# A change to a kernel

A Trainium2 kernel in raw Bass. Each change is traced through the code before it is run; then its result is given, and at the end why.

## The inputs

From the reference program:

~~~python
kernel_name = 'mk_xattn_ffn_d1_seqx_r4_51f25f'
~~~

The reference program's inputs, by name, type and shape:

~~~text
x: float32 [4, 512, 512]
itok_BxS_13_99985: int32 [4, 512]
ctx_2048: float32 [4, 512, 512]
L0_ffn_router_w: float32 [8, 512]
L0_ffn_wg: float32 [8, 512, 512]
L0_ffn_wu: float32 [8, 512, 512]
L0_ffn_wd: float32 [8, 512, 512]
~~~

## The kernel

This version passes the check below. Parts that the changes do not touch are left out, as marked.

~~~python
from contextlib import ExitStack
import concourse.bass as bass
from concourse import mybir
ALU = mybir.AluOpType
ACT = mybir.ActivationFunctionType
X = mybir.AxisListType.X
F32 = mybir.dt.float32
F32R = mybir.dt.float32r
BF16 = mybir.dt.bfloat16
F16 = mybir.dt.float16
I16 = mybir.dt.int16
I32 = mybir.dt.int32
U32 = mybir.dt.uint32
P = 128
N = 2048
D = 512
K = D // P
TILES = N // P
E1, E2 = 4, 8
B1 = TILES + E1 - 1
B2 = TILES + E2 - 1
# ... lines 22 to 24 left out
QMAX = 127.0
CAP = N + P
FILLER_BLOCK = E2 * CAP
SCRATCH_ROWS = FILLER_BLOCK + P
# ... lines 29 to 34 stand in the diff
DVE_COLS = 512
# ... lines 36 to 48 stand in the diff
EXTRA_CUTS = (0, 704, 1376, 2048)
SCALE_PIECES = len(EXTRA_CUTS) - 1
FIRST_PIECE = (3, 11)
EXTRA_SUMS = {FIRST_PIECE[i] + j: (i, j) for i in range(2) for j in range(SUM_PIECES)}
# ... lines 53 to 56 left out
def moe_program(nc, x_in, tokens_in, ctx_in, router_in, weights_in, out):
    with ExitStack() as whole:
        stack = [whole]
        def sb(name, shape, dt):
            return stack[-1].enter_context(nc.sbuf_tensor(name, shape, dt))
        def sem(name):
            return whole.enter_context(nc.semaphore(name))
        x1_rows = nc.dram_tensor("x1_rows", [SCRATCH_ROWS, ROW], F32).ap()
        bank = [whole.enter_context(nc.psum_tensor(f"bank{i}", [P, D], F32)) for i in range(8)]
# ... lines 66 to 72 left out
        row = [sb(f"row{i}", [P, ROW], F32) for i in range(ROWS)]
        squares = sb("squares", [P, D], F32)
        x1T = sb("x1T", [P, D], F32)
        filler = sb("filler", [P, ROW], F32)
        ident = sb("ident", [P, P], F32)
        ident16 = sb("ident16", [P, P], BF16)
        before = sb("before", [P, P], F32)
# ... lines 80 to 85 left out
        iota = sb("iota", [P, P], F32)
# ... lines 87 to 89 left out
        token1 = sb("token1", [P, TILES], F32)
# ... lines 91 to 95 left out
        earlier = sb("earlier", [P, E1 * TILES], F32)
# ... lines 97 to 119 left out
        ln2 = [sb(f"ln2_{i}", [P, 5], F32) for i in range(2)]
# ... lines 121 to 126 left out
        ebase16 = sb("ebase16", [P, E2], BF16)
        early_full = sb("early_full", [P, E2], I32)
        expert_block = sb("expert_block", [P, E2], F32)
# ... lines 130 to 132 left out
        taken_full_ends = sb("taken_full_ends", [P, 3 * E2], I32)
        late_first = sb("late_first", [P, RUNS], F32)
        early_reached, late_reached = sb("early_reached", [P, E2 + 2], F32), sb("late_reached", [P, RUNS + 2], F32)
        early_delta, late_delta = sb("early_delta", [P, E2 + 2], F32), sb("late_delta", [P, RUNS + 2], F32)
        expert_step = sb("expert_step", [P, RUNS], F32)
        in_run = [sb(f"in_run{i}", [P, RUNS], F32) for i in range(2)]
        picked = [sb(f"picked{i}", [P, RUNS + 2], F32) for i in range(2)]
# ... lines 140 to 150 stand in the diff
        fac = [sb(f"fac{i}", [P, 3], F32) for i in range(2)]
        with ExitStack() as inner:
            stack.append(inner)
            h = sb("h", [P, D], F32)
# ... lines 155 to 180 left out
        def cols_of(slots, col, n=1):
            if slots[0] < EARLY:
                tile, first = staged[slots[0] // 3], slots[0] % 3
            else:
                tile, first = late_rows, slots[0] - EARLY
            if len(slots) == 1:
                return tile[:, first * ROW + col:first * ROW + col + n]
            three = tile[:, first * ROW:(first + len(slots)) * ROW].rearrange("p (s c) -> p s c", c=ROW)
            return three[:, :, col:col + n]
        hT_ps, pT_ps, x1T_ps, y_ps = bank[0], bank[1], bank[2], bank[3]
        a_ps = [bank[4], bank[5]]
        counts_ps, mean_ps, logits_ps = bank[6][:, 0:E2], bank[6], bank[7]
        tT_ps = bank[0][:, 0:D // 2].bitcast(BF16)
# ... lines 194 to 200 stand in the diff
        iota_read, part_made = sem("iota_read"), sem("part_made")
        consts_ready = sem("consts_ready")
        ctx_in_sem = [sem(f"ctx_in{e}") for e in range(E1)]
        ctx_hi_ready, ctx_lo_ready = sem("ctx_hi_ready"), sem("ctx_lo_ready")
        router_sum_ready, router_mean_ready, centred = (
            sem(n) for n in ("router_sum_ready", "router_mean_ready", "centred"))
        sorting, sort_pe, placing = sem("sorting"), sem("sort_pe"), sem("placing")
        hot_ready, pool_hot_ready = sem("hot_ready"), sem("pool_hot_ready")
        flagged, blocks_hot_ready, pool_hi_ready = sem("flagged"), sem("blocks_hot_ready"), sem("pool_hi_ready")
        table_read, sorted1, experts1_ready, tables1_ready, gathering = (
            sem(n) for n in ("table_read", "sorted1", "experts1_ready", "tables1_ready", "gathering"))
        staged_in = [sem(f"staged_in{i}") for i in range(2)]
        staged_early_in = [sem(f"staged_early_in{i}") for i in range(2)]
        abs_ready, mean_ready, w_mean_ready, w_scale_ready = (
            sem(n) for n in ("abs_ready", "mean_ready", "w_mean_ready", "w_scale_ready"))
        dve_part, act_part, cut_ready = sem("dve_part"), sem("act_part"), sem("cut_ready")
        extra_in, extra_abs_ready, extra_total_ready, extra_mean_ready, extra_scale_ready, extra_part = (
            sem(n) for n in ("extra_in", "extra_abs_ready", "extra_total_ready", "extra_mean_ready", "extra_scale_ready",
                             "extra_part"))
        x_in_sem = [sem(f"x_in{i}") for i in range(RING)]
        stats_ready, moments_ready, var_ready, rstd1_ready = (
            sem(n) for n in ("stats_ready", "moments_ready", "var_ready", "rstd1_ready"))
        h_ready, hT_ready, hT_hi_ready, hT_lo_ready = (sem(n) for n in ("h_ready", "hT_ready", "hT_hi_ready", "hT_lo_ready"))
        a_ready, sil_ready, p_ready = (sem(n) for n in ("a_ready", "sil_ready", "p_ready"))
        pT_ready, pT_hi_ready, pT_lo_ready = (sem(n) for n in ("pT_ready", "pT_hi_ready", "pT_lo_ready"))
        y_ready, x1_ready, mean2_ready, norm2 = (sem(n) for n in ("y_ready", "x1_ready", "mean2_ready", "norm2"))
        squares_ready, largest_ready = sem("squares_ready"), sem("largest_ready")
        x1T_ready, x1T_copied, logits_ready = (sem(n) for n in ("x1T_ready", "x1T_copied", "logits_ready"))
        best_ready, choice_ready, onehot_ready = sem("best_ready"), sem("choice_ready"), sem("onehot_ready")
# ... lines 230 to 240 stand in the diff
            sem(n) for n in ("prod_ready", "amax_ready", "inv_ready", "r_scale_ready", "out_scale_ready"))
        r8_ready, rT_ps_ready, rT_ready = (sem(n) for n in ("r8_ready", "rT_ps_ready", "rT_ready"))
        d_ready, out_ready, out_done = sem("d_ready"), sem("out_ready"), sem("out_done")
        POOL_TILES = 3
        def landed(b):
# ... lines 246 to 251 stand in the diff
            sp.dma_start(token_ids[:, :], tokens_in).then_inc(token_in, 16)
            sp.dma_start(router[:, :], router_in).then_inc(router_landed, 16)
            def load_context(e):
                sp.dma_start(ctx_raw[e], ctx_in[e]).then_inc(ctx_in_sem[e], 16)
            def load_weights(i):
                if i in (2, 3):
                    sp.dma_start(staged_of(i), weights_in[ORDER[i]]).then_inc(staged_early_in[i - 2], 16)
                    return
                if i >= 4:
                    last = i - 4 if i < 6 else i - 2
                    sp.wait_ge(dve_part, last + 1)
                    sp.wait_ge(act_part, last + 1)
                sp.dma_start(staged_of(i), weights_in[ORDER[i]]).then_inc(staged_in[i % 2], 16)
# ... lines 265 to 268 left out
            sp.wait_ge(gathering, 2)
            load_context(2)
            load_weights(2)
            load_weights(3)
            load_context(3)
            for i in range(4, len(ORDER)):
                load_weights(i)
# ... lines 276 to 281 stand in the diff
                if i == FIRST_PIECE[1] + ABOVE + 1:
                    sp.wait_ge(extra_part, SCALE_PIECES)
                    sp.dma_start(extra, weights_in[EXTRA[1]]).then_inc(extra_in, 16)
            def load(s):
                first = sp.value_load(base[s >= EARLY][s:s + 1, 0:1], min_val=0, max_val=SCRATCH_ROWS - P)
                sp.dma_start(cols_of([s], 0, ROW), x1_rows[bass.ds(first, P)]).then_inc(x1_in[s], 16)
            sp.wait_ge(slots_ready, 1)
            for b in range(EARLY_AFTER - ROWS + 1, EARLY_AFTER + 1):
                sp.wait_ge(row_out[b % ROWS], landed(b))
            for s in range(EARLY):
                if s % 3 == 0:
# ... lines 293 to 315 stand in the diff
            pool.iota(iota_i[:, :], [[1, P]], base=0, channel_multiplier=0).then_inc(made, 1)
            pool.iota(token1_i[:, :], [[P, TILES]], base=1, channel_multiplier=1).then_inc(made, 1)
            pool.memset(ones_wide, 1.0).then_inc(made, 1)
            pool.memset(before[:, :], 0.0).then_inc(made, 1)
            pool.memset(ones[:, :], 1.0).then_inc(made, 1)
            pool.wait_ge(made, 4)
            pool.affine_select(before[:, :], before[:, :], [[-1, P]], ALU.is_ge, 1.0, base=0,
                               channel_multiplier=1).then_inc(made, 1)
            pool.memset(ident[:, :], 0.0).then_inc(made, 1)
            pool.wait_ge(made, 7)
            pool.affine_select(ident[:, :], ident[:, :], [[-1, P]], ALU.not_equal, 1.0, base=0,
                               channel_multiplier=1).then_inc(made, 1)
            pool.memset(half_powers[:, :], -0.5).then_inc(made, 1)
            pool.memset(minus_one[:, :], -1.0).then_inc(made, 1)
            pool.memset(expert_step[:, :], 1.0).then_inc(made, 1)
            pool.memset(filler[:, :], 1.0).then_inc(made, 1)
            pool.wait_ge(made, 11)
            pool.memset(expert_step[:, 0:1], 0.0).then_inc(made, 1)
            pool.memset(expert_step[:, E2:E2 + 1], 1.0 - E2).then_inc(made, 1)
            pool.memset(expert_step[:, 2 * E2:], 0.0).then_inc(made, 1)
            pool.memset(early_first[:, 0:1], 0.0).then_inc(made, 1)
            pool.memset(late_first[:, 0:1], float(EARLY)).then_inc(made, 1)
            for runs, reached, delta in ((E2, early_reached, early_delta), (RUNS, late_reached, late_delta)):
# ... lines 339 to 346 stand in the diff
            pool.wait_ge(iota_read, 1)
            pool.memset(part_of_block, 1.0 / P).then_inc(part_made, 1)
            pool.wait_ge(placing, 1)
            wide = [P, TILES, B1]
# ... lines 351 to 379 left out
            def quantising(b):
                deviation_of(b)
                steps_of(b)
            def deviation_of(b):
                if not 0 <= b < B1:
                    return
                s, r = ln2[b % 2], row[b % ROWS]
                pool.wait_ge(squares_ready, b + 1)
# ... lines 388 to 393 stand in the diff
                pool.wait_ge(norm2, 7 * b + 1)
                pool.wait_ge(largest_ready, b + 1)
                pool.tensor_tensor(r[:, RSTD:INV + 1], s[:, 2:4], half_powers[:, :], ALU.pow).then_inc(norm2, 1)
# ... lines 397 to 404 stand in the diff
                pool.tensor_scalar(r[:, CUBE:CUBE + 1], s[:, 4:5], s[:, 4:5], s[:, 4:5],
                                   ALU.mult, ALU.mult).then_inc(norm2, 1)
            def place(b):
                if not 0 <= b < B1:
                    return
                if b >= ROWS:
                    pool.wait_ge(row_out[b % ROWS], landed(b - ROWS))
# ... lines 412 to 414 left out
            def store(b):
                if not 0 <= b < B1:
                    return
                pool.wait_ge(store_at_ready, b + 1)
                pool.wait_ge(norm2, 7 * b + 7)
                pool.indirect_dma_start(x1_rows, bass.IndirectOffsetOnAxis(ap=store_at[b % ROWS][:, :], axis=0),
                                        row[b % ROWS][:, :], None, bounds_check=SCRATCH_ROWS - 1, oob_is_err=False)\
                    .then_inc(row_out[b % ROWS], 16)
# ... lines 423 to 446 left out
            def factors_of(group):
                slots = list(GROUPS[group])
                few = slice(slots[0], slots[-1] + 1)
                late = slots[0] >= EARLY
                first, n = (EARLY, B2 - EARLY) if late else (0, EARLY)
                gu, gud = (by_slot[late][:, i * n + slots[0] - first:i * n + slots[-1] + 1 - first, None] for i in (0, 1))
# ... lines 453 to 479 stand in the diff
                    output_scale(u - 1)
                if 0 <= u - 4 < B2:
                    scatter(u - 4)
                for group in range(1, len(GROUPS)):
                    if u == GROUPS[group][0] - 1:
                        factors_of(group)
            pool.wait_ge(out_done, 16 * B2)
        @block.scalar
        def _(act):
# ... lines 489 to 536 left out
            def square(b):
# ... lines 538 to 542 left out
                nc.scalar.activation(squares[:, :], row[b % ROWS][:, 0:D], ACT.Square,
                                     bias=row[b % ROWS][:, NEG:NEG + 1],
                                     accum_out=ln2[b % 2][:, 1:2]).then_inc(squares_ready, 1)
# ... lines 546 to 595 left out
            def copy_by_slot(late):
                act.wait_ge(blocks_ready, late + 1)
                nc.scalar.activation(by_slot[late][:, :], by_slot_ps[late], ACT.Copy).then_inc(by_slot_ready, 1)
# ... lines 599 to 647 left out
            relu_square(1)
            quantise_prod(0)
            evict_tT(3)
            for u in range(2, STEPS):
# ... lines 652 to 658 stand in the diff
        @block.vector
        def _(dve):
            chain = sem("chain")
            count = [0]
# ... lines 663 to 666 left out
            dve.wait_ge(made, 2)
# ... lines 668 to 673 left out
            for e in range(1, E1):
                last = dve.tensor_scalar(at_least[:, e * TILES:(e + 1) * TILES], token_ids[:, :],
# ... lines 676 to 682 left out
            dve.wait_ge(made, 3)
            dve.tensor_tensor_scan(scan[:, :], ones_wide, member[:, :], 0.0, ALU.mult, ALU.add)
            link(dve.tensor_reduce(per_expert, m3, X, ALU.add))
            link(dve.tensor_tensor(earlier[:, :], scan[:, :], member[:, :], ALU.subtract))
            dve.sem_inc(sorting, 1)
            dve.wait_ge(router_landed, 16)
            dve.tensor_reduce(router_sum[:, :], router[:, :].rearrange("p (k e) -> p e k", k=K), X,
                              ALU.add).then_inc(router_sum_ready, 1)
# ... lines 691 to 697 stand in the diff
            link(dve.tensor_scalar(blocks, count_ps, 1.0 / P, 0.5 - 0.5 / P, ALU.max, ALU.add))
            link(dve.tensor_tensor(excess, blocks, count_ps, ALU.subtract))
            link(dve.tensor_tensor_scan(excess_sum, ones[:, 0:E1], excess, 0.0, ALU.mult, ALU.add))
            link(dve.tensor_tensor(lift, excess_sum, excess, ALU.subtract))
            wide = [P, E1, TILES]
            rank3 = bank[7][:, 0:E1 * TILES].rearrange("p (e t) -> p e t", e=E1)
# ... lines 704 to 711 left out
            wide = [P, TILES, B1]
            dve.tensor_tensor(block_hot, iota[:, None, 0:B1].to_broadcast(wide),
                              place_block[:, :, None].to_broadcast(wide), ALU.is_equal).then_inc(flagged, 1)
# ... lines 715 to 722 left out
            dve.tensor_scalar(gather1[:, :], table_ps, -1.0, 0.0, ALU.add, ALU.max).then_inc(sorted1, 1)
            wide = [P, B1, E1 - 1]
            started13 = started1[:, :].rearrange("p (b e) -> p b e", b=B1)
            link(dve.tensor_tensor(started13, iota[:, 0:B1, None].to_broadcast(wide),
                                   small[:, 4:5, 1:].to_broadcast(wide), ALU.is_ge))
            link(dve.tensor_reduce(expert1_f[:, :], started13, X, ALU.add))
            dve.tensor_copy(expert1[:, :], expert1_f[:, :]).then_inc(experts1_ready, 1)
            dve.tensor_scalar(pad1[:, :], table_ps, 0.0, BEYOND, ALU.is_equal, ALU.mult).then_inc(tables1_ready, 1)
# ... lines 731 to 737 stand in the diff
            dve.tensor_tensor(router3, router3, router_sum[:, None, :].to_broadcast([P, K, E2]),
                              ALU.subtract).then_inc(centred, 1)
            def low_half(e, part):
                first = part * K * D // 2
                cols = slice(e * K * D + first, e * K * D + first + K * D // 2)
                if part == 0:
                    dve.wait_ge(*((ctx_hi_ready, e + 1) if e < 2 else (pool_hi_ready, e - 1)))
                ins = dve.tensor_tensor(ctx_lo[:, cols], ctx_raw[e][:, first:first + K * D // 2],
# ... lines 746 to 753 left out
            def scale_of(i):
                m = ORDER[i]
                dve.wait_ge(w_mean_ready, i + 1)
                dve.reciprocal(w_scale[:, m:m + 1], w_mean[:, m:m + 1]).then_inc(w_scale_ready, 1)
# ... lines 758 to 771 left out
            def extra_total(x, i):
                dve.wait_ge(extra_abs_ready, SUM_PIECES * (x + 1))
                dve.tensor_reduce(abs_sum[:, 2 * i + 1:2 * i + 2], extra_sum[:, SUM_PIECES * x:SUM_PIECES * (x + 1)],
                                  X, ALU.add).then_inc(extra_total_ready, 1)
# ... lines 776 to 779 left out
            def extra_scale(x):
                m = EXTRA[x]
                dve.wait_ge(extra_mean_ready, x + 1)
                dve.reciprocal(w_scale[:, m:m + 1], w_mean[:, m:m + 1]).then_inc(extra_scale_ready, 1)
# ... lines 784 to 830 left out
            def residual(b):
# ... lines 832 to 834 left out
                if b >= 2:
                    dve.wait_ge(norm2, 7 * (b - 1))
                if b >= ROWS:
                    dve.wait_ge(row_out[b % ROWS], landed(b - ROWS))
                dve.scalar_tensor_tensor(row[b % ROWS][:, 0:D], y_ps[:, :], 1.0, x[b % RING], ALU.mult,
                                         ALU.add, accum_out=ln2[b % 2][:, 0:1]).then_inc(x1_ready, 1)
# ... lines 841 to 846 left out
            def largest(b):
# ... lines 848 to 850 left out
                dve.tensor_scalar(squares[:, :], squares[:, :], 0.0, 1e-37, ALU.max, ALU.max,
                                  accum_out=ln2[b % 2][:, 3:4]).then_inc(largest_ready, 1)
# ... lines 853 to 878 left out
            def next_link(ins):
                count[0] += 1
                ins.then_inc(chain, 1)
            def after_links():
                dve.wait_ge(chain, count[0])
            def slot_tables(late, runs, reached, first, delta):
                one, pick = in_run[late], picked[late]
                after_links()
# ... lines 887 to 904 stand in the diff
                after_links()
                dve.tensor_tensor_reduce(picked[late][:, 0:runs], one[:, 0:runs], gu_mean[:, 0:runs], 1.0, 0.0,
# ... lines 907 to 916 stand in the diff
            def early_slots():
                dve.wait_ge(counted, EARLY_AFTER + 1)
                next_link(dve.tensor_scalar(early_full[:, :], counts_ps, 1.0 / P, 0.5 / P - 0.5, ALU.mult, ALU.add))
                after_links()
                dve.sem_inc(counts_read, 1)
                dve.tensor_tensor(early_delta[:, 1:E2], expert_block[:, 1:], early_full[:, 0:E2 - 1], ALU.subtract)
# ... lines 923 to 932 left out
                next_link(dve.tensor_tensor(taken_full_ends[:, 0:E2], early_left[:, :], early_capped[:, 0:E2],
                                            ALU.subtract))
                yield
                after_links()
                next_link(dve.tensor_scalar(late_delta[:, 0:1], taken_full_ends[:, 0:1], -1.0 - EARLY, None, ALU.add))
                yield
# ... lines 939 to 945 stand in the diff
                after_links()
                dve.sem_inc(counts_read, 1)
                next_link(dve.tensor_tensor_scan(late_first[:, 1:], at[:, E2:], at[:, 0:2 * E2], float(EARLY),
                                                 ALU.add, ALU.subtract))
                dve.tensor_tensor(late_delta[:, 1:2 * E2], at[:, 1:2 * E2], at[:, E2:3 * E2 - 1], ALU.subtract)
                dve.tensor_scalar(late_delta[:, 2 * E2:RUNS], at[:, 3 * E2 - 1:], -1.0, float(FILLER_BLOCK // P),
# ... lines 952 to 955 left out
            def mean_products():
                means = w_mean[:, :].rearrange("p (e k) -> p k e", k=3)
                wide = [P, 2, E2]
                gu, gud = (m[:, 0:2 * E2].rearrange("p (r e) -> p r e", r=2) for m in (gu_mean, gud_mean))
# ... lines 960 to 971 left out
            def quantise(b):
                if not 0 <= b < B2:
                    return
                dve.wait_ge(x1_in[b], 16)
                if b >= 2:
                    dve.wait_ge(tT_ready, b - 1)
                else:
                    dve.wait_ge(hT_ready, B1)
                dve.tensor_scalar(t8[b % 2][:, :], cols_of([b], 0, D), cols_of([b], NEG), cols_of([b], SCALE),
                                  ALU.add, ALU.mult).then_inc(t8_ready, 1)
            def product_of(b):
                if not 0 <= b < B2:
                    return
                dve.wait_ge(u_ready, b + 1)
                dve.wait_ge(relu2_ready, b + 1)
                if b >= 2:
                    dve.wait_ge(r8_ready, b - 1)
                dve.tensor_tensor(prod[b % 2][:, :], u_ps[b % 2][:, :], relu2[:, :], ALU.mult)\
                    .then_inc(prod_ready, 1)
            def largest_product(b):
                if not 0 <= b < B2:
                    return
                dve.wait_ge(prod_ready, b + 1)
                if b >= 2:
                    dve.wait_ge(out_scale_ready, b - 1)
                f = fac[b % 2]
                dve.tensor_reduce(f[:, 0:1], prod[b % 2][:, :], X, ALU.max,
                                  apply_absolute_value=True).then_inc(amax_ready, 1)
            def product_scale(b):
                if not 0 <= b < B2:
                    return
# ... lines 1003 to 1012 stand in the diff
                dve.wait_ge(d_ready, b + 1)
                dve.wait_ge(out_scale_ready, b + 1)
                dve.scalar_tensor_tensor(cols_of([b], 0, D), down_bank(b)[:, :], out_scale[:, b:b + 1],
                                         cols_of([b], 0, D), ALU.mult, ALU.add).then_inc(out_ready, 1)
# ... lines 1017 to 1127 left out
            top_logits(B1 - 1)
            choice(B1 - 1)
            one_hot(B1 - 1)
            quantise(2)
# ... lines 1132 to 1156 stand in the diff
            pe.wait_ge(made, 6)
            pe.wait_ge(sorting, 1)
            width = E1 * TILES
            pe.matmul(bank[7][:, 0:width], before[:, :], member[:, :], start=True, stop=False)
            pe.matmul(bank[7][:, 0:width], ones[:, :], earlier[:, :], start=False, stop=True)
# ... lines 1162 to 1167 left out
            for i in range(TILES - POOL_TILES):
# ... lines 1169 to 1173 left out
                last = pe.matmul(bank[6][:, 0:B1], row_hot[:, POOL_TILES + i, :], block_hot[:, POOL_TILES + i, :],
                                 start=(i == 0), stop=(i == TILES - POOL_TILES - 1))
            last.then_inc(sort_pe, 1)
            pe.wait_ge(table_read, 1)
            pe.wait_ge(consts_ready, 1)
            pe.matmul(counts_ps, ones16[:, :], ebase16[:, :], start=True, stop=True)
            def transpose1(ps, src):
                for k in range(K):
                    last = pe.transpose(ps[:, k * P:(k + 1) * P], src[:, k * P:(k + 1) * P], ident[:, :])
                return last
            def product1(ps, hi, lo, e, b=None):
                pairs = [(hi, ctx_hi), (hi, ctx_lo), (lo, ctx_hi)]
                for n, (left, right) in enumerate(pairs):
# ... lines 1187 to 1192 left out
                    for k in range(K):
                        last = pe.matmul(ps[:, :], left[:, k * P:(k + 1) * P],
# ... lines 1195 to 1247 left out
            def transpose_x1(b):
# ... lines 1249 to 1253 left out
                transpose1(x1T_ps, row[b % ROWS]).then_inc(x1T_ready, 1)
            def logits(b):
# ... lines 1256 to 1260 left out
                for k in range(K):
                    last = pe.matmul(logits_ps[:, 0:E2], x1T[:, k * P:(k + 1) * P],
                                     router[:, k * E2:(k + 1) * E2], start=(k == 0), stop=(k == K - 1))
                last.then_inc(logits_ready, 1)
# ... lines 1265 to 1278 left out
            def transpose2(ps, src):
                for k in range(K):
                    last = pe.transpose(ps[:, k * P:(k + 1) * P], src[:, k * P:(k + 1) * P].bitcast(BF16),
                                        ident16[:, :])
                return last
            def product2(ps, left, e, kind):
                for k in range(K):
                    last = pe.matmul(ps[:, :], left[:, k * P:(k + 1) * P],
# ... lines 1287 to 1290 left out
            def load_ffn_expert(b):
                if not 0 <= b < B2:
                    return
                if b in (0, EARLY):
                    pe.wait_ge(experts2_ready, 1 if b < EARLY else 2)
                ffn_expert[b] = pe.value_load(expert2[b >= EARLY][b:b + 1, 0:1], min_val=0, max_val=E2 - 1)
            def spread_means(late):
                if late:
                    pe.wait_ge(counts_read, 2)
# ... lines 1300 to 1306 stand in the diff
                    return
# ... lines 1308 to 1313 stand in the diff
            def gate_product(b):
                if not 0 <= b < B2:
                    return
                pe.wait_ge(qT_ready, b + 1)
# ... lines 1318 to 1322 left out
                if b == 1:
                    pe.wait_ge(by_slot_ready, 1)
# ... lines 1325 to 1344 left out
            def down_product(b):
                if not 0 <= b < B2:
                    return
                pe.wait_ge(rT_ready, b + 1)
# ... lines 1349 to 1362 stand in the diff
                    pe.matmul(bank[3][:, :], iota16[:, :], iota16[:, None, :].to_broadcast([P, K, P]),
                              start=True, stop=True)
            sum_mean(0)
# ... lines 1366 to 1417 left out
            load_ffn_expert(3)
            transpose_r(0)
            for u in range(3, B2):
# ... lines 1421 to 1433 stand in the diff
def kernel(x, itok_BxS_13_99985, ctx_2048, L0_ffn_router_w, L0_ffn_wg, L0_ffn_wu, L0_ffn_wd):
    import numpy as np
    import concourse.bacc as bacc
# ... lines 1437 to 1456 left out
~~~

## The check

Each version is built for the chip and then run in the instruction-level simulator with its race detector on. The run must end, and the outputs must be finite and agree with the reference within bounds. A version can fail by a data race, a semaphore race, a deadlock, NaN or inf, wrong values, a read of memory that it has not written, or a refusal by the build. The simulator fills memory that was never written with NaN and refuses most reads of bytes that still belong to an earlier tile. The race detector takes semaphore waits and drains, with what follows from them, as order. Queue order serves between TensorE's matmuls and transposes, except in the row-tile case below; on another engine it does not order a compute instruction's write after an earlier compute instruction's read, whatever the distance. It also counts as data races, when nothing orders them, two engines on one PSUM bank and 32-partition quadrant, reads included; two matmuls from different row tiles of one tiling mode into one bank and quadrant; and two Pool instructions in which different Q7 cores both read or both write the same 16 partitions, the cores being counted from each operand's start partition. A wait on an engine's compute instruction covers its earlier compute instructions. Most reads of SBUF or PSUM bytes last written under another tensor's name are refused, padding included.

## Change 1, to the kernel above

~~~diff
--- before.py
+++ after.py
@@ -29,6 +29,7 @@
 ROW = D + 8
 RSTD, INV, SCALE, NEG, TOKEN, CUBE = range(D, D + 6)
 BEYOND = 1.0e9
+MASKED = 1 << 20
 EARLY, EARLY_AFTER = 5, 14
 FULL = 9
 RUNS = 2 * E2 + 1
@@ -36,13 +37,11 @@
 RING, ROWS = 5, 3
 WARM_UP = (4, 5, 4)
 TICKS, STEPS = B1 + 1, B2 + 5
-SIZES = 3
 GROUPS = [range(0, 3), range(3, EARLY), range(EARLY, FULL), range(9, 11), range(11, 15), range(15, 19), range(19, B2)]
 EXTRA = (21, 22)
 ORDER = [m for m in range(MATS) if m not in EXTRA]
 ABOVE = 2
 assert len(ORDER) == TICKS + ABOVE
-FIRST_FILLS = 2
 X_MATRIX = 19
 X_USERS = range(RING - 1, B1, RING)
 SUM_PIECES = 4
@@ -140,11 +139,13 @@
         slot_block = [sb(f"slot_block{i}", [P, 2], F32) for i in range(2)]
         base = [sb(f"base{i}", [P, 1], I32) for i in range(2)]
         expert2 = [sb(f"expert2_{i}", [P, 1], I32) for i in range(2)]
-        bound = sb("bound", [P, E2], I32)
+        run_last = sb("run_last", [P, RUNS], F32)
+        begins = sb("begins", [P, 1], F32)
         gu_mean, gud_mean = sb("gu_mean", [P, RUNS], F32), sb("gud_mean", [P, RUNS], F32)
-        slot_means = [sb(f"slot_means{i}", [P, 2], F32) for i in range(2)]
-        spread = sb("spread", [P, 2 * B2], F32)
-        by_slot = [sb("by_slot0", [P, 2 * EARLY], F32), sb("by_slot1", [P, 2 * (B2 - EARLY)], F32)]
+        slot_means = [sb("slot_means0", [P, 2], F32), sb("slot_means1", [P, 3], F32)]
+        spread = sb("spread", [P, 3 * (B2 - EARLY)], F32)
+        by_slot = [sb("by_slot0", [P, 2 * EARLY], F32), sb("by_slot1", [P, 3 * (B2 - EARLY)], F32)]
+        masked, late_token = sb("masked", [P, B2 - EARLY], I32), sb("late_token", [P, B2 - EARLY], I32)
         cap_scale, down_size = sb("cap_scale", [P, B2], F32), sb("down_size", [P, B2], F32)
         least_max = sb("least_max", [P, B2], F32)
         out_scale = sb("out_scale", [P, B2], F32)
@@ -194,7 +195,7 @@
         g_ps, u_ps = [bank[4], bank[3]], [bank[1], bank[2]]
         rT_ps, d_ps = bank[7][:, 0:D // 2].bitcast(BF16), [bank[5], bank[6]]
         router_ps = bank[4][:, 0:E2]
-        by_slot_ps = [bank[3][:, 0:2 * EARLY], bank[6][:, 256:256 + 2 * (B2 - EARLY)]]
+        by_slot_ps = [bank[3][:, 0:2 * EARLY], bank[0][:, 256:256 + 3 * (B2 - EARLY)]]
         def down_bank(b):
             return {B2 - 2: u_ps[1], B2 - 1: g_ps[1]}.get(b, d_ps[b % 2])
         made, token_in, router_landed = sem("made"), sem("token_in"), sem("router_landed")
@@ -230,11 +231,11 @@
         ranked, index_ready, counted, counts_read = (sem(n) for n in ("ranked", "index_ready", "counted", "counts_read"))
         store_at_ready = sem("store_at_ready")
         row_out = [sem(f"row_out{i}") for i in range(ROWS)]
-        filler_out, bound_ready, filled = sem("filler_out"), sem("bound_ready"), sem("filled")
+        filler_out, masked_ready, late_token_ready = (sem(n) for n in ("filler_out", "masked_ready", "late_token_ready"))
         slots_ready, experts2_ready, blocks_ready = (sem(n) for n in ("slots_ready", "experts2_ready", "blocks_ready"))
         spread_ready, by_slot_ready = sem("spread_ready"), sem("by_slot_ready")
         x1_in = [sem(f"x1_in{s}") for s in range(B2)]
-        sizes = sem("sizes")
+        first_sizes, sizes = sem("first_sizes"), sem("sizes")
         t8_ready, tT_ready, qT_ready = (sem(n) for n in ("t8_ready", "tT_ready", "qT_ready"))
         g_ready, u_ready, relu_ready, relu2_ready = (sem(n) for n in ("g_ready", "u_ready", "relu_ready", "relu2_ready"))
         prod_ready, amax_ready, inv_ready, r_scale_ready, out_scale_ready = (
@@ -246,6 +247,8 @@
             return 16 * (b // ROWS + 1)
         def group_of(s):
             return next(i for i, slots in enumerate(GROUPS) if s in slots)
+        def sizes_of(group):
+            return 3 * group
         block = whole.enter_context(nc.Block())
         @block.sync
         def _(sp):
@@ -276,6 +279,9 @@
                 if i == 5:
                     sp.wait_ge(made, 12)
                     sp.dma_start(x1_rows[FILLER_BLOCK:SCRATCH_ROWS], filler[:, :]).then_inc(filler_out, 16)
+                if i == 12:
+                    heads = x1_rows[0:FILLER_BLOCK].rearrange("(e c) w -> c e w", c=CAP)
+                    sp.dma_start(heads[0:P], filler[:, None, :].to_broadcast([P, E2, ROW])).then_inc(filler_out, 16)
                 if i == FIRST_PIECE[0] + ABOVE + 1:
                     sp.wait_ge(ctx_lo_ready, E1)
                     sp.dma_start(extra, weights_in[EXTRA[0]]).then_inc(extra_in, 16)
@@ -293,23 +299,12 @@
                     sp.wait_ge(dve_part, len(ORDER) - 1 + s // 3)
                     sp.wait_ge(act_part, len(ORDER) - 1 + s // 3)
                 load(s)
-            def fill(e):
-                last = sp.value_load(bound[0:1, e:e + 1], min_val=0, max_val=FILLER_BLOCK - P)
-                sp.dma_start(x1_rows[bass.ds(last, P)], filler[:, :]).then_inc(filled, 16)
-            sp.wait_ge(bound_ready, 1)
-            for e in range(FIRST_FILLS):
-                fill(e)
             sp.wait_ge(slots_ready, 2)
             for b in range(B1 - ROWS, B1):
                 sp.wait_ge(row_out[b % ROWS], landed(b))
             sp.wait_ge(y_ready, B1)
-            for s in range(EARLY, FULL):
-                load(s)
-            for e in range(FIRST_FILLS, E2):
-                fill(e)
-            sp.wait_ge(filled, E2 * 16)
-            sp.wait_ge(filler_out, 16)
-            for s in range(FULL, B2):
+            sp.wait_ge(filler_out, 32)
+            for s in range(EARLY, B2):
                 load(s)
         @block.gpsimd
         def _(pool):
@@ -339,8 +334,9 @@
                 pool.memset(reached[:, runs:runs + 1], 0.0).then_inc(made, 1)
                 pool.memset(delta[:, runs:runs + 1], 0.0).then_inc(made, 1)
                 pool.memset(delta[:, runs + 1:], 1.0).then_inc(made, 1)
-            pool.memset(early_delta[:, 0:1], -1.0).then_inc(made, 1)
+            pool.memset(early_delta[:, 0:1], 0.0).then_inc(made, 1)
             pool.memset(gu_mean[:, 2 * E2:], 1.0).then_inc(made, 1)
+            pool.memset(run_last[:, 2 * E2:], float(FILLER_BLOCK)).then_inc(made, 1)
             pool.memset(gud_mean[:, 2 * E2:], 1.0).then_inc(made, 1)
             for r in row:
                 pool.memset(r[:, CUBE + 1:], 0.0).then_inc(made, 1)
@@ -388,6 +384,10 @@
                 pool.tensor_scalar(s[:, 2:3], s[:, 1:2], 1e-10 / D, 1e-10 * EPS, ALU.mult, ALU.add).then_inc(norm2, 1)
                 pool.tensor_copy(r[:, TOKEN:TOKEN + 1].bitcast(I32), gather1[:, b:b + 1]).then_inc(norm2, 1)
             def steps_of(b):
+                roots_of(b)
+                ratio_of(b)
+                cube_of(b)
+            def roots_of(b):
                 if not 0 <= b < B1:
                     return
                 s, r = ln2[b % 2], row[b % ROWS]
@@ -397,8 +397,17 @@
                 pool.wait_ge(norm2, 7 * b + 3)
                 pool.tensor_scalar(r[:, SCALE:SCALE + 1], r[:, INV:INV + 1], r[:, RSTD:RSTD + 1], QMAX,
                                    ALU.min, ALU.mult).then_inc(norm2, 1)
+            def ratio_of(b):
+                if not 0 <= b < B1:
+                    return
+                s, r = ln2[b % 2], row[b % ROWS]
+                pool.wait_ge(norm2, 7 * b + 3)
                 pool.tensor_scalar(s[:, 4:5], r[:, INV:INV + 1], s[:, 3:4], r[:, RSTD:RSTD + 1],
                                    ALU.mult, ALU.mult).then_inc(norm2, 1)
+            def cube_of(b):
+                if not 0 <= b < B1:
+                    return
+                s, r = ln2[b % 2], row[b % ROWS]
                 pool.wait_ge(norm2, 7 * b + 5)
                 pool.tensor_scalar(s[:, 4:5], s[:, 4:5], 1.0, 1.0 / QMAX, ALU.max, ALU.mult).then_inc(norm2, 1)
                 pool.wait_ge(norm2, 7 * b + 6)
@@ -453,27 +462,44 @@
                 for s in slots:
                     pool.wait_ge(x1_in[s], 16)
                 pool.wait_ge(by_slot_ready, late + 1)
+                if slots[0] == EARLY:
+                    pool.tensor_scalar(masked[:, :], by_slot[1][:, 2 * n:3 * n], token1[:, 0:1], float(MASKED),
+                                       ALU.is_ge, ALU.mult).then_inc(masked_ready, 1)
                 pool.tensor_tensor(cap_scale[:, few, None], cols_of(slots, CUBE), gu, ALU.mult).then_inc(sizes, 1)
                 pool.tensor_tensor(down_size[:, few, None], cols_of(slots, CUBE), gud, ALU.mult).then_inc(sizes, 1)
-                pool.wait_ge(sizes, SIZES * group + 1)
+                pool.wait_ge(sizes, sizes_of(group - 1) + 1)
                 pool.tensor_tensor(least_max[:, few], cap_scale[:, few], minus_one[:, few], ALU.pow).then_inc(sizes, 1)
+                if late:
+                    which = slice(slots[0] - EARLY, slots[-1] + 1 - EARLY)
+                    pool.wait_ge(masked_ready, 1)
+                    pool.tensor_tensor(late_token[:, which, None], cols_of(slots, TOKEN).bitcast(I32),
+                                       masked[:, which, None], ALU.add).then_inc(late_token_ready, 1)
             def output_scale(b):
-                pool.wait_ge(sizes, SIZES * (group_of(b) + 1))
+                if group_of(b) == 0:
+                    pool.wait_ge(first_sizes, 3)
+                else:
+                    pool.wait_ge(sizes, sizes_of(group_of(b)))
                 pool.wait_ge(amax_ready, b + 1)
                 pool.tensor_scalar(out_scale[:, b:b + 1], fac[b % 2][:, 0:1], least_max[:, b:b + 1],
                                    down_size[:, b:b + 1], ALU.max, ALU.mult).then_inc(out_scale_ready, 1)
             def scatter(b):
                 pool.wait_ge(out_ready, b + 1)
-                pool.indirect_dma_start(out, bass.IndirectOffsetOnAxis(ap=cols_of([b], TOKEN).bitcast(I32), axis=0),
+                if b < EARLY:
+                    token = cols_of([b], TOKEN).bitcast(I32)
+                else:
+                    pool.wait_ge(late_token_ready, group_of(b) - group_of(EARLY) + 1)
+                    token = late_token[:, b - EARLY:b - EARLY + 1]
+                pool.indirect_dma_start(out, bass.IndirectOffsetOnAxis(ap=token, axis=0),
                                         cols_of([b], 0, D), None, bounds_check=N - 1, oob_is_err=False)\
                     .then_inc(out_done, 16)
             deviation_of(B1 - 1)
             store(B1 - 3)
-            steps_of(B1 - 1)
             place(B1 - 2)
-            factors_of(0)
+            roots_of(B1 - 1)
+            store(B1 - 2)
+            ratio_of(B1 - 1)
             place(B1 - 1)
-            store(B1 - 2)
+            cube_of(B1 - 1)
             store(B1 - 1)
             for u in range(STEPS):
                 if 0 <= u - 1 < B2:
@@ -652,7 +678,7 @@
                 relu_square(u)
                 if u > 2:
                     evict_tT(u + 1)
-                if u == 3:
+                if u == 4:
                     copy_by_slot(1)
                 evict_rT(u - 2)
                 quantise_prod(u - 1)
@@ -691,7 +717,7 @@
             dve.wait_ge(made, 8)
             dve.tensor_copy(ident16[:, :], ident[:, :])
             dve.tensor_copy(before16[:, :], before[:, :])
-            dve.tensor_scalar(expert_block[:, :], iota[:, 0:E2], float(CAP // P), None, ALU.mult)
+            dve.tensor_scalar(expert_block[:, :], iota[:, 0:E2], float(CAP // P), 1.0, ALU.mult, ALU.add)
             dve.tensor_copy(early_reached[:, E2 + 1:], token1[:, 0:1])
             dve.tensor_copy(late_reached[:, RUNS + 1:], token1[:, 0:1])
             dve.wait_ge(sort_pe, 1)
@@ -731,7 +757,8 @@
             dve.tensor_scalar(valid[:, :], table_ps, 0.0, None, ALU.is_gt).then_inc(table_read, 1)
             dve.tensor_copy(ones16[:, :], ones[:, :])
             dve.tensor_scalar(from16[:, :], before[:, :], -1.0, 1.0, ALU.mult, ALU.add)
-            dve.tensor_scalar(ebase16[:, :], iota[:, 0:E2], float(CAP // P), None, ALU.mult).then_inc(consts_ready, 1)
+            dve.tensor_scalar(ebase16[:, :], iota[:, 0:E2], float(CAP // P), 1.0, ALU.mult,
+                              ALU.add).then_inc(consts_ready, 1)
             router3 = router[:, :].rearrange("p (k e) -> p k e", k=K)
             dve.wait_ge(router_mean_ready, 1)
             link(dve.tensor_scalar(router_sum[:, :], router_ps, 1.0 / D, None, ALU.mult))
@@ -887,18 +914,25 @@
                 next_link(dve.tensor_scalar(reached[:, 0:runs], first[:, 0:runs], token1[:, 0:1], None, ALU.is_lt))
                 yield
                 after_links()
-                next_link(dve.tensor_tensor_reduce(pick[:, 0:runs + 2], reached[:, :], delta[:, :], 1.0, 0.0,
-                                                   ALU.mult, ALU.add, slot_block[late][:, 0:1]))
+                dve.tensor_tensor_reduce(pick[:, 0:runs + 2], reached[:, :], delta[:, :], 1.0, 0.0,
+                                         ALU.mult, ALU.add, slot_block[late][:, 0:1])
+                next_link(dve.tensor_tensor(one[:, 0:runs], reached[:, 0:runs], reached[:, 1:runs + 1], ALU.subtract))
                 yield
                 after_links()
-                dve.tensor_scalar(base[late][:, :], slot_block[late][:, 0:1], float(P), float(FILLER_BLOCK),
-                                  ALU.mult, ALU.min).then_inc(slots_ready, 1)
+                if late:
+                    next_link(dve.tensor_tensor_reduce(picked[0][:, 0:runs], one[:, 0:runs], run_last[:, 0:runs],
+                                                       1.0, 0.0, ALU.mult, ALU.add, begins[:, 0:1]))
+                    after_links()
+                    dve.scalar_tensor_tensor(base[1][:, :], slot_block[1][:, 0:1], float(P), begins[:, 0:1],
+                                             ALU.mult, ALU.min).then_inc(slots_ready, 1)
+                else:
+                    dve.tensor_scalar(base[0][:, :], slot_block[0][:, 0:1], float(P), None,
+                                      ALU.mult).then_inc(slots_ready, 1)
                 next_link(dve.tensor_tensor_reduce(pick[:, 0:runs], reached[:, 0:runs], expert_step[:, 0:runs],
                                                    1.0, 0.0, ALU.mult, ALU.add, slot_block[late][:, 1:2]))
                 yield
                 after_links()
                 dve.tensor_copy(expert2[late][:, :], slot_block[late][:, 1:2]).then_inc(experts2_ready, 1)
-                next_link(dve.tensor_tensor(one[:, 0:runs], reached[:, 0:runs], reached[:, 1:runs + 1], ALU.subtract))
                 yield
             def slot_factors(late, runs, slots):
                 one, n = in_run[late], len(slots)
@@ -907,10 +941,16 @@
                                          ALU.mult, ALU.add, slot_means[late][:, 0:1])
                 next_link(dve.tensor_tensor_reduce(picked[1 - late][:, 0:runs], one[:, 0:runs], gud_mean[:, 0:runs],
                                                    1.0, 0.0, ALU.mult, ALU.add, slot_means[late][:, 1:2]))
+                kinds = 2
+                if late:
+                    kinds = 3
+                    dve.wait_ge(slots_ready, 2)
+                    next_link(dve.scalar_tensor_tensor(slot_means[1][:, 2:3], slot_block[1][:, 0:1], float(P),
+                                                       base[1][:, 0:1], ALU.mult, ALU.subtract))
                 yield
                 after_links()
-                wide = [P, 2, n]
-                dve.tensor_tensor(spread[:, 0:2 * n].rearrange("p (k s) -> p k s", k=2),
+                wide = [P, kinds, n]
+                dve.tensor_tensor(spread[:, 0:kinds * n].rearrange("p (k s) -> p k s", k=kinds),
                                   ident[:, None, slots[0]:slots[0] + n].to_broadcast(wide),
                                   slot_means[late][:, :, None].to_broadcast(wide), ALU.mult).then_inc(spread_ready, 1)
                 yield
@@ -939,7 +979,8 @@
             def late_slots():
                 at = taken_full_ends
                 dve.wait_ge(counted, B1)
-                dve.tensor_copy(bound[:, :], counts_ps).then_inc(bound_ready, 1)
+                next_link(dve.tensor_scalar(run_last[:, 0:2 * E2].rearrange("p (r e) -> p r e", r=2),
+                                            counts_ps[:, None, :].to_broadcast([P, 2, E2]), -float(P), None, ALU.add))
                 dve.tensor_scalar(at[:, E2:2 * E2], counts_ps, 1.0 / P, 0.5 / P - 0.5, ALU.mult, ALU.add)
                 next_link(dve.tensor_scalar(at[:, 2 * E2:], counts_ps, 1.0 / P, 0.5 - 0.5 / P, ALU.mult, ALU.add))
                 yield
@@ -1003,10 +1044,24 @@
                 f = fac[b % 2]
                 dve.wait_ge(amax_ready, b + 1)
                 dve.reciprocal(f[:, 1:2], f[:, 0:1]).then_inc(inv_ready, 1)
-                dve.wait_ge(sizes, SIZES * (group_of(b) + 1))
+                if group_of(b) == 0:
+                    dve.wait_ge(first_sizes, 3)
+                else:
+                    dve.wait_ge(sizes, sizes_of(group_of(b)))
                 dve.wait_ge(inv_ready, b + 1)
                 dve.tensor_scalar(f[:, 2:3], f[:, 1:2], cap_scale[:, b:b + 1], QMAX, ALU.min, ALU.mult)\
                     .then_inc(r_scale_ready, 1)
+            def first_factors():
+                slots = list(GROUPS[0])
+                few = slice(slots[0], slots[-1] + 1)
+                gu, gud = (by_slot[0][:, i * EARLY:i * EARLY + len(slots), None] for i in (0, 1))
+                for s in slots:
+                    dve.wait_ge(x1_in[s], 16)
+                dve.wait_ge(by_slot_ready, 1)
+                dve.tensor_tensor(cap_scale[:, few, None], cols_of(slots, CUBE), gu, ALU.mult).then_inc(first_sizes, 1)
+                dve.tensor_tensor(down_size[:, few, None], cols_of(slots, CUBE), gud, ALU.mult).then_inc(first_sizes, 1)
+                dve.wait_ge(first_sizes, 1)
+                dve.reciprocal(least_max[:, few], cap_scale[:, few]).then_inc(first_sizes, 1)
             def output(b):
                 if not 0 <= b < B2:
                     return
@@ -1132,25 +1187,35 @@
             cut(B1 + ABOVE)
             row_index(B1 - 1)
             product_of(0)
+            first_factors()
             largest_product(0)
             product_scale(0)
             quantise(3)
             late = late_slots()
             next(late)
             product_of(1)
-            for u in range(2, STEPS):
-                next(late, None)
-                next(late, None)
-                if u > 2:
+            for _ in range(4):
+                next(late)
+            largest_product(1)
+            product_scale(1)
+            quantise(4)
+            next(late)
+            product_of(2)
+            largest_product(2)
+            product_scale(2)
+            for _ in late:
+                pass
+            quantise(5)
+            product_of(3)
+            for u in range(4, STEPS):
+                if u > 4:
                     quantise(u + 1)
-                next(late, None)
-                next(late, None)
                 largest_product(u - 1)
-                next(late, None)
+                if u == B2:
+                    output(u - 4)
                 product_scale(u - 1)
-                next(late, None)
-                next(late, None)
-                output(u - 4)
+                if u != B2:
+                    output(u - 4)
                 product_of(u)
         @block.tensor
         def _(pe):
@@ -1300,7 +1365,7 @@
                 else:
                     pe.wait_ge(x1_ready, B1)
                 pe.wait_ge(spread_ready, late + 1)
-                n = 2 * (B2 - EARLY) if late else 2 * EARLY
+                n = 3 * (B2 - EARLY) if late else 2 * EARLY
                 pe.matmul(by_slot_ps[late], ones[:, :], spread[:, 0:n], start=True, stop=True).then_inc(blocks_ready, 1)
             def transpose_q(b):
                 if not 0 <= b < B2:
@@ -1308,6 +1373,8 @@
                 pe.wait_ge(t8_ready, b + 1)
                 if b >= 1:
                     pe.wait_ge(qT_ready, b)
+                    if b == EARLY + 1:
+                        pe.wait_ge(by_slot_ready, 2)
                 else:
                     pe.wait_ge(hT_lo_ready, B1)
                 transpose2(tT_ps, t8[b % 2]).then_inc(tT_ready, 1)
@@ -1349,14 +1416,12 @@
                 if b == 0:
                     pe.wait_ge(cut_ready, MATS)
                     pe.wait_ge(p_ready, B1 - 1)
-                elif b == 1:
-                    pe.wait_ge(by_slot_ready, 2)
-                elif b < B2 - 2:
-                    pe.wait_ge(out_ready, b - 1)
                 elif b == B2 - 2:
                     pe.wait_ge(prod_ready, B2 - 1)
-                else:
+                elif b == B2 - 1:
                     pe.wait_ge(relu_ready, B2 - 1)
+                elif b > 1:
+                    pe.wait_ge(out_ready, b - 1)
                 product2(down_bank(b), rT[b % 2], ffn_expert[b], 2).then_inc(d_ready, 1)
             def warm_up(n):
                 for _ in range(n):
@@ -1421,13 +1486,13 @@
                 gate_product(u)
                 up_product(u)
                 load_ffn_expert(u + 1)
+                if u == 4:
+                    spread_means(1)
                 transpose_q(u + 1)
-                if u == 3:
-                    spread_means(1)
                 transpose_r(u - 2)
                 down_product(u - 3)
+            down_product(B2 - 3)
             transpose_r(B2 - 2)
-            down_product(B2 - 3)
             down_product(B2 - 2)
             transpose_r(B2 - 1)
             down_product(B2 - 1)
~~~

### Trace

1. Hunks in order.
- Constants: `MASKED` added; `SIZES`, `FIRST_FILLS` removed.
- SBUF: `bound` out; `run_last`, `begins`, `masked`, `late_token` in; `spread` [P,54], `by_slot1` [P,54], `slot_means1` [P,3].
- `by_slot_ps[1]` moves from bank 6 to `bank[0][:, 256:310]`.
- Semaphores: `bound_ready`, `filled` out; `masked_ready`, `late_token_ready`, `first_sizes` in; `sizes_of(group) = 3 * group`.
- SP: filler DMA to the first 128 rows of each expert region at i == 12; `fill` removed; late loads wait `filler_out` 32.
- Pool: `early_delta[0]` 0.0, one more `made` increment, `steps_of` split, `masked`/`late_token`, `factors_of(0)` removed, tail reordered.
- ACT: `copy_by_slot(1)` at u == 4.
- DVE: `expert_block`, `ebase16` plus 1; `slot_tables` reordered with clamp `begins`; third kind in `slot_factors`; `run_last`; `first_factors`; unrolled start of the last loop.
- PE: n = 54, wait in `transpose_q(6)`, `down_product` waits, `spread_means(1)` at u == 4, tail swap.

2. Constants. TILES 16, B1 19, B2 23, EARLY 5, STEPS 28, CAP 2176, CAP // P 17, RUNS 17, late slots 5 to 22 (18).

3. `sizes`. Pool groups 1 to 6 give three increments each. Group 1 waits `sizes_of(0) + 1` = 1, group 6 waits 16; consumers wait 3·g, reached after group g. `first_sizes` counts 1, 2, 3 on DVE; the reciprocal waits 1, consumers 3. Consistent.

4. `made`. The new memset stands after the 21st or so increment; the printed waits (up to 12) are unaffected. Any wait on a later count is in lines left out.

5. The old DVE loop. `for u in range(2, STEPS)` called `output(u - 4)`: u = 2, 3 give b = -2, -1, which return early. So the first real output is u = 4, b = 0. The new loop begins at 4 and keeps it. `quantise`: old u = 3 gave quantise(4), u = 4 gave quantise(5). New: 4 and 5 explicit, then u = 5 gives 6. `largest_product`: 1, 2 explicit, u = 4 gives 3. `product_of`: 2, 3 explicit, u = 4 gives 4. None is lost or doubled.

6. Deadlock around `quantise(5)`? It now stands before `product_of(3)` and `output(0)`. It waits `x1_in[5]` and `tT_ready` 4. SP's load(5) needs `slots_ready` 2, given by the drained `late` generator earlier on DVE, and the last three `row_out`, given by Pool's tail before its STEPS loop. Pool's tail needs `store_at_ready` and `norm2`; `place(B1-1)` depends on `row_index(B1-1)`, which precedes on DVE. `tT_ready` 4 is transpose_q(3), before the PE loop, as `quantise(3)` and `load_ffn_expert(3)` suggest; `quantise(4)` waits only 3. No cycle appears.

7. PE at u = 3: gate(3), up(3), load_ffn_expert(4), transpose_q(4), transpose_r(1), down(0). up(3) reuses `u_ps[1]`, freed by product_of(1). gate(3) uses bank 3. transpose_r(1) needs quantise_prod(1), from product_scale(1). All precede `quantise(5)`. At u = 4: gate(4) needs `qT_ready` 5 from evict_tT(4), ACT u = 3. up(4) reuses `u_ps[0]`, product_of(2). load_ffn_expert(5) needs `experts2_ready` 2, `spread_means(1)` needs `spread_ready` 2, both from the drained generator. ACT u = 4: relu_square(4) needs `relu2` freed by product_of(3), behind quantise(5), which is free by step 6; evict_tT(5) needs transpose_q(5); copy_by_slot(1). The chain advances.

8. Pool's order. `factors_of(1)` runs at u = 2 (slots 3, 4), `factors_of(2)` at u = 4 and waits `by_slot_ready` 2, after output_scale(3) and scatter(0). scatter(0) needs output(0), DVE u = 4, after product_scale(3), which needs `sizes` 3. largest_product(2) waits `out_scale_ready` 1, Pool u = 1, needing `first_sizes` 3. Satisfied in order.

9. Bank 0. `tT_ps` covers fp32 columns 0 to 255, the spread matmul 256 to 309, one bank. PE order at u = 4: `spread_means(1)` then transpose_q(5). Does the matmul collide with ACT's evict_tT(4)? gate(4) earlier waits `qT_ready` 5, so that read is complete. ACT reads evict_tT(5) after `tT_ready` 6, covering the earlier matmul; then copy_by_slot(1) waits `blocks_ready` 2. Does this read collide with transpose_q(5)? It follows evict_tT(5)'s wait on the same queue, so it starts after. transpose_q(6) waits `by_slot_ready` 2. Closed.

10. Data in bank 0 across the transpose. The Trainium skill, "PSUM — Partial Sum Buffer", states that a 2-byte transpose clears the bank's bits, not data, so columns 256 to 309 survive until ACT reads them.

11. Bank 6. `down_product(1)` writes `d_ps[1]` = bank 6 at PE u = 4 and lost its wait `by_slot_ready` 2. `counts_ps` is in bank 6, read by DVE in `late_slots`. `spread_means(1)` waits `counts_read` 2 and stands earlier at u = 4. `counts_read` is raised after `after_links()`, which covers the linked third read and the two before it. Ordered. `mean_ps` users in bank 6 end before `cut_ready` MATS, awaited at down(0).

12. `spread`. Late write after PE's early read: early matmul waits `x1_ready` B1; ACT's copy gives `by_slot_ready` 1, which `first_factors` waits on DVE. Ordered.

13. `slot_tables` late. `picked[0]` write follows `after_links()`; its earlier writes were linked. `one` is written after the link on `reached`. The later reduce into `pick` follows the first, covered by the linked `one` instruction. In `slot_factors`, `picked[late]` follows `after_links()`; `base[1]` read waits `slots_ready` 2. `run_last[:, 16]` comes from Pool's memset, placed between `gu_mean` and `gud_mean`. An unchanged numeric wait would miss `gud_mean` directly, but DVE's later waits on Pool's `norm2` cover all earlier Pool compute instructions.

14. Head DMA. `heads[0:P]` writes rows e·2176 + 0..127, source broadcast. Stores start at block 17e + 1, since `ebase16` sums 128·(17e+1); 128 + 2048 = 2176 fits. No overlap with stores in fact. The indirect store names `x1_rows` whole; the earlier filler DMA at i == 5 is equally unordered with stores, so only disjoint addresses close this. `filler` is ready by `made` 12 at i == 5. `filler_out` is awaited only at its full 32. Early loads read full blocks only, or, for slot offsets, block 1 + s: `early_delta[0]` 0 plus token1 = s + 1. For e ≥ 1 the deltas use the shifted `expert_block`; lines 923 to 932 are left out. `late_delta[0]` keeps `-1.0 - EARLY`: s + 1 + taken − 1 − EARLY. If `taken` includes the shifted `expert_block`, it shifts by itself, and this agrees.

15. Masking. `begins` = count end − 128; base = min(block·128, begins); overlap d = block·128 − base. Duplicates are partitions p < d, that is d ≥ p + 1 = `token1[:, 0]`; these get 2^20 and fail `bounds_check`. For an expert with under 128 rows, the overlap lands in the head filler. The duplicates read rows already stored, under waits on the last `row_out`. Filler tokens are bits 0x3F800000; adding 2^20 stays positive. For the filler run the difference is 0 or more, masked or out of bounds.

16. Legality on Pool. `late_token` add has all three int32; the Trainium skill, "GPSIMD Engine Reference", names that an exact add. `masked` is fp32 in, int32 out with `is_ge`, `mult` on Pool; the Trainium skill does not say whether the build accepts it. All operands start at partition 0. `masked` read waits `masked_ready`; scatter waits `late_token_ready` 1 for group 2, 5 for group 6.

17. Pool tail. `norm2` order for b = 18: roots 129, 130 (7·18 = 126), ratio 131, cube 132, 133; store waits 133. PE tail: down(20) needs `rT_ready` 21 and `out_ready` 19, from DVE u = 22; at u = 23 output(19) moves before product_scale(22), needing down(19) from PE u = 22. No cycle.

18. Weighing. No certain fault follows. The riskiest new access is ACT's read of bank 0 beside the transposes, closed by `pe.wait_ge(by_slot_ready, 2)` and gate(4)'s `qT_ready` wait. Residual risks are the Pool compare with int32 output and the head DMA beside indirect stores. The forecast is a pass.

Verdict before the run: it passes the check (chance of passing: 66 in 100).

### Result

The version passed the check. It also gave the right result on a Trainium2 chip.

## Why change 1 passed

A near version failed with a data race:

~~~text
PsumBankConflict: PSUM bank conflict (core 0): PE WRITE(bank0) and the earlier Activation READ(bank0) both use PSUM bank 0, partitions 0-31, and nothing orders them: the earlier instruction is Activation instruction #178 and engine PE is only synchronized with Activation instructions through #177.
Prior Instruction I-1780 : ACT Activation wait:S[blocks_ready]>=2 out=[dt.float32@by_slot1_set:[[54, 128], [1, 54]]] in=[dt.float32@bank0_set+256:[[512, 128], [1, 54]], 0, 1, 0] func=ActivationFunctionType.Copy  update:S[by_slot_ready]++1
[cut]
~~~

From that version to this one:

~~~diff
--- before.py
+++ after.py
@@ -1374,4 +1374,6 @@
                 if b >= 1:
                     pe.wait_ge(qT_ready, b)
+                    if b == EARLY + 1:
+                        pe.wait_ge(by_slot_ready, 2)
                 else:
                     pe.wait_ge(hT_lo_ready, B1)
~~~

The weakest place is PSUM bank 0. The change moves `by_slot_ps[1]` to `bank[0][:, 256:256 + 3 * (B2 - EARLY)]`, columns 256 to 309, beside `tT_ps` in columns 0 to 255. The check's rule, also stated in the Trainium skill, "PSUM — Partial Sum Buffer", is that two engines on one bank and 32-partition quadrant collide even at disjoint columns.

ACT at u == 4 runs `evict_tT(5)`, then `copy_by_slot(1)`. PE's next write to bank 0 is `transpose_q(6)` at u == 5. Its older wait, `pe.wait_ge(qT_ready, b)` with b = 6, reaches `evict_tT(5)` but not the copy behind it. The added `pe.wait_ge(by_slot_ready, 2)` under `b == EARLY + 1` waits on the copy itself.

The near version lacks those lines. Its message names the copy: I-1780, `wait:S[blocks_ready]>=2`, reading `bank0_set+256`, 54 columns. PE was synchronized through Activation #177 and the copy is #178, one short. The PE instruction is cut from the message; the added wait runs only in `transpose_q(6)`, directly before its write to bank 0, and with it the check passes, so that is the write. Before the change the table lay in bank 6, and `down_product(1)` carried the same wait. On a chip the skill page gives error 1004 and wrong reads for such a collision; the near version on a chip is not run.

The trace in hindsight. Step 9 decided it, naming the wait in transpose_q(6); step 18 ranked it first. Step 4's "after the 21st or so increment" is false: 17 increments to `late_first`, 6 in the loop, then 2, so the `run_last` memset is the 26th; the conclusion stands. Step 13's "its earlier writes were linked" is not exact: the first early reduce into `pick` and the `gu_mean` reduce in `slot_factors` carry no link, and the linked instruction after each covers them. Steps 6, 7, 9, 11 and 14 rested on left-out lines: the place of transpose_q(3), the waits of the `up_product` and `evict_tT` bodies, the last `mean_ps` user, the slot deltas. The result settles that the build accepts the Pool `is_ge` with int32 `masked`, and that the check finds no race between the head DMA and the indirect stores.

To carry over. When a PSUM view moves into free columns of a bank that another engine writes, find the next TensorE write to that bank after each new ScalarE or VectorE read, and check that its wait reaches that read, not only an earlier instruction of the same engine.
